# Extra waits before the LayerNorm statistics are gathered in the dense stage (`gather_z`, `gather_d`)

A Trainium2 kernel in raw Bass, reviewed for correctness before it was run.

## The reference

~~~python
import numpy as np
import jax
import jax.numpy as jnp
def _softmax(x, axis=-1):
    return jax.nn.softmax(x, axis=axis)
def _gelu(x):
    return jax.nn.gelu(x, approximate=True)
def _silu(x):
    return jax.nn.silu(x)
def _sigmoid(x):
    return jax.nn.sigmoid(x)
def _layernorm(x, axis=-1, eps=1e-05):
    m = jnp.mean(x, axis=axis, keepdims=True)
    v = jnp.var(x, axis=axis, keepdims=True)
    return (x - m) / jnp.sqrt(v + eps)
def _scatter_add(tgt, idx, src, axis=0):
    return tgt.at[idx].add(src)
def _segment_sum(src, seg, n):
    return jax.ops.segment_sum(src, seg, n)
kernel_name = 'mk_seq_postln_d2_jaxref_r4_dcd784'
def setup_inputs(seed: int=0):
    np.random.seed(seed)
    _w = jnp.asarray
    def _L0_attn_setup():
        import jax, jax.numpy as jnp
        import numpy as np
        DT = 1.0
        N_HEAD = 16
        key = jax.random.key(seed)
        ks = jax.random.split(key, 10)
        B, T, D = (2, 512, 256)
        s = 1.0 / np.sqrt(D)
        return {'x': jax.random.normal(ks[0], (B, T, D), dtype=jnp.float32), 'Wq': jax.random.uniform(ks[1], (D, D), jnp.float32, -s, s), 'bq': jnp.zeros((D,), jnp.float32), 'Wk': jax.random.uniform(ks[2], (D, D), jnp.float32, -s, s), 'bk': jnp.zeros((D,), jnp.float32), 'Wv': jax.random.uniform(ks[3], (D, D), jnp.float32, -s, s), 'bv': jnp.zeros((D,), jnp.float32), 'Wo': jax.random.uniform(ks[4], (D, D), jnp.float32, -s, s), 'bo': jnp.zeros((D,), jnp.float32), 'alpha': jnp.float32(0.01)}
    _L0_attn_in = _L0_attn_setup()
    def _L0_ffn_setup():
        import jax, jax.numpy as jnp
        import numpy as np
        BLOCK = 16
        _GRID = jnp.array([0.0, 0.5, 1.0, 1.5, 2.0, 3.0, 4.0, 6.0], dtype=jnp.float32)
        _MID = jnp.array([0.25, 0.75, 1.25, 1.75, 2.5, 3.5, 5.0], dtype=jnp.float32)
        def fp4_quant_dequant(x):
            shape = x.shape
            xb = x.reshape(shape[:-1] + (shape[-1] // BLOCK, BLOCK))
            scale = jnp.max(jnp.abs(xb), axis=-1, keepdims=True) / 6.0
            scale = jnp.maximum(scale, jnp.float32(1e-12))
            xn = xb / scale
            idx = jnp.searchsorted(_MID, jnp.abs(xn))
            q = _GRID[idx] * jnp.sign(xn) * scale
            return q.reshape(shape)
        def fp4_linear(x, w):
            xq = fp4_quant_dequant(x)
            wq = fp4_quant_dequant(w)
            return jnp.einsum('bsk,nk->bsn', xq, wq)
        key = jax.random.key(seed)
        k1, k2, k3, k4 = jax.random.split(key, 4)
        H, I = (256, 704)
        x = jax.random.normal(k1, (4, 1024, H), dtype=jnp.float32)
        w_gate = jax.random.normal(k2, (I, H), dtype=jnp.float32) * 0.02
        w_up = jax.random.normal(k3, (I, H), dtype=jnp.float32) * 0.02
        w_down = jax.random.normal(k4, (H, I), dtype=jnp.float32) * 0.02
        return {'x': x, 'w_gate': w_gate, 'w_up': w_up, 'w_down': w_down}
    _L0_ffn_in = _L0_ffn_setup()
    def _L1_attn_setup():
        import jax, jax.numpy as jnp
        import numpy as np
        B, T, C = (2, 512, 256)
        H, M = (16, 64)
        D = C // H
        key = jax.random.key(seed)
        ks = jax.random.split(key, 6)
        x = jax.random.normal(ks[0], (B, T, C), dtype=jnp.float32)
        Wqkv = jax.random.normal(ks[1], (3 * C, C), dtype=jnp.float32) / np.sqrt(C)
        bqkv = jax.random.normal(ks[2], (3 * C,), dtype=jnp.float32) * 0.02
        Wout = jax.random.normal(ks[3], (C, C), dtype=jnp.float32) / np.sqrt(C)
        bout = jax.random.normal(ks[4], (C,), dtype=jnp.float32) * 0.02
        proj = jax.random.normal(ks[5], (H, D, M), dtype=jnp.float32) / np.sqrt(D)
        return {'x': x, 'Wqkv': Wqkv, 'bqkv': bqkv, 'Wout': Wout, 'bout': bout, 'proj': proj}
    _L1_attn_in = _L1_attn_setup()
    def _L1_ffn_setup():
        import jax, jax.numpy as jnp
        import numpy as np
        B, S, H, E, K = (2, 512, 256, 8, 2)
        FF = 4 * H
        EPS = 1e-05
        key = jax.random.key(seed)
        ks = jax.random.split(key, 5)
        rn = lambda k, shape, scale: jax.random.normal(k, shape, dtype=jnp.float32) * scale
        return {'x': rn(ks[0], (B, S, H), 1.0), 'router_W': rn(ks[1], (H, E), H ** (-0.5)), 'router_b': jnp.zeros((E,), jnp.float32), 'ln_g': jnp.ones((E, H), jnp.float32), 'ln_b': jnp.zeros((E, H), jnp.float32), 'W1': rn(ks[2], (E, H, FF), H ** (-0.5)), 'b1': jnp.zeros((E, FF), jnp.float32), 'W2': rn(ks[3], (E, FF, H), FF ** (-0.5)), 'b2': jnp.zeros((E, H), jnp.float32)}
    _L1_ffn_in = _L1_ffn_setup()
    _d = {'L0_attn_x': _L0_attn_in['x'], 'L0_attn_Wq': _L0_attn_in['Wq'], 'L0_attn_bq': _L0_attn_in['bq'], 'L0_attn_Wk': _L0_attn_in['Wk'], 'L0_attn_bk': _L0_attn_in['bk'], 'L0_attn_Wv': _L0_attn_in['Wv'], 'L0_attn_bv': _L0_attn_in['bv'], 'L0_attn_Wo': _L0_attn_in['Wo'], 'L0_attn_bo': _L0_attn_in['bo'], 'L0_attn_alpha': _L0_attn_in['alpha'], 'L0_ffn_w_gate': _L0_ffn_in['w_gate'], 'L0_ffn_w_up': _L0_ffn_in['w_up'], 'L0_ffn_w_down': _L0_ffn_in['w_down'], 'L1_attn_Wqkv': _L1_attn_in['Wqkv'], 'L1_attn_bqkv': _L1_attn_in['bqkv'], 'L1_attn_Wout': _L1_attn_in['Wout'], 'L1_attn_bout': _L1_attn_in['bout'], 'L1_attn_proj': _L1_attn_in['proj'], 'L1_ffn_router_W': _L1_ffn_in['router_W'], 'L1_ffn_router_b': _L1_ffn_in['router_b'], 'L1_ffn_ln_g': _L1_ffn_in['ln_g'], 'L1_ffn_ln_b': _L1_ffn_in['ln_b'], 'L1_ffn_W1': _L1_ffn_in['W1'], 'L1_ffn_b1': _L1_ffn_in['b1'], 'L1_ffn_W2': _L1_ffn_in['W2'], 'L1_ffn_b2': _L1_ffn_in['b2']}
    _x0 = _d['L0_attn_x']
    _d['L0_attn_x'] = jax.random.normal(jax.random.fold_in(jax.random.key(seed), 1), (2, 2048, 256), dtype=_x0.dtype)
    del _x0
    return _d
def reference(L0_attn_x, L0_attn_Wq, L0_attn_bq, L0_attn_Wk, L0_attn_bk, L0_attn_Wv, L0_attn_bv, L0_attn_Wo, L0_attn_bo, L0_attn_alpha, L0_ffn_w_gate, L0_ffn_w_up, L0_ffn_w_down, L1_attn_Wqkv, L1_attn_bqkv, L1_attn_Wout, L1_attn_bout, L1_attn_proj, L1_ffn_router_W, L1_ffn_router_b, L1_ffn_ln_g, L1_ffn_ln_b, L1_ffn_W1, L1_ffn_b1, L1_ffn_W2, L1_ffn_b2):
    def _L0_attn_ref(x, Wq, bq, Wk, bk, Wv, bv, Wo, bo, alpha):
        import jax, jax.numpy as jnp
        import numpy as np
        DT = 1.0
        N_HEAD = 16
        B, T, D = x.shape
        H = N_HEAD
        hd = D // H
        scale = hd ** (-0.5)
        q = (x @ Wq.T + bq).reshape(B, T, H, hd)
        k = (x @ Wk.T + bk).reshape(B, T, H, hd)
        v = (x @ Wv.T + bv).reshape(B, T, H, hd)
        scores = jnp.einsum('bqhd,bkhd->bhqk', q, k) * scale
        idx = jnp.arange(T)
        lag = jnp.abs(idx[:, None] - idx[None, :]).astype(jnp.float32)
        decay = jnp.exp(-alpha * lag * DT)
        scores = scores * decay
        attn = jax.nn.softmax(scores, axis=-1)
        out = jnp.einsum('bhqk,bkhd->bqhd', attn, v).reshape(B, T, D)
        return out @ Wo.T + bo
    def _L0_ffn_ref(x, w_gate, w_up, w_down):
        import jax, jax.numpy as jnp
        import numpy as np
        BLOCK = 16
        _GRID = jnp.array([0.0, 0.5, 1.0, 1.5, 2.0, 3.0, 4.0, 6.0], dtype=jnp.float32)
        _MID = jnp.array([0.25, 0.75, 1.25, 1.75, 2.5, 3.5, 5.0], dtype=jnp.float32)
        def fp4_quant_dequant(x):
            shape = x.shape
            xb = x.reshape(shape[:-1] + (shape[-1] // BLOCK, BLOCK))
            scale = jnp.max(jnp.abs(xb), axis=-1, keepdims=True) / 6.0
            scale = jnp.maximum(scale, jnp.float32(1e-12))
            xn = xb / scale
            idx = jnp.searchsorted(_MID, jnp.abs(xn))
            q = _GRID[idx] * jnp.sign(xn) * scale
            return q.reshape(shape)
        def fp4_linear(x, w):
            xq = fp4_quant_dequant(x)
            wq = fp4_quant_dequant(w)
            return jnp.einsum('bsk,nk->bsn', xq, wq)
        gate = fp4_linear(x, w_gate)
        y = fp4_linear(x, w_up)
        h = jax.nn.silu(gate) * y
        return fp4_linear(h, w_down)
    def _L1_attn_ref(x, Wqkv, bqkv, Wout, bout, proj):
        import jax, jax.numpy as jnp
        import numpy as np
        B, T, C = (2, 512, 256)
        H, M = (16, 64)
        D = C // H
        b, t, c = x.shape
        h, d, m = proj.shape
        qkv = x @ Wqkv.T + bqkv
        q, k, v = jnp.split(qkv, 3, axis=-1)
        to_heads = lambda z: z.reshape(b, t, h, d).transpose(0, 2, 1, 3)
        q, k, v = (to_heads(q), to_heads(k), to_heads(v))
        qf, kf, vf = (q.astype(jnp.float32), k.astype(jnp.float32), v.astype(jnp.float32))
        pf = proj.astype(jnp.float32)
        q_prime = jax.nn.relu(jnp.einsum('bhtd,hdm->bhtm', qf, pf))
        k_prime = jax.nn.relu(jnp.einsum('bhtd,hdm->bhtm', kf, pf))
        k_cumsum = jnp.cumsum(k_prime, axis=2)
        kv_prod = jnp.einsum('bhtm,bhtd->bhtmd', k_prime, vf)
        kv_cumsum = jnp.cumsum(kv_prod, axis=2)
        context = jnp.einsum('bhtm,bhtmd->bhtd', q_prime, kv_cumsum)
        norm = jnp.einsum('bhtm,bhtm->bht', q_prime, k_cumsum)
        out = context / (norm[..., None] + 1e-06)
        out = out.astype(x.dtype).transpose(0, 2, 1, 3).reshape(b, t, c)
        return out @ Wout.T + bout
    def _L1_ffn_ref(x, router_W, router_b, ln_g, ln_b, W1, b1, W2, b2):
        import jax, jax.numpy as jnp
        import numpy as np
        B, S, H, E, K = (2, 512, 256, 8, 2)
        FF = 4 * H
        EPS = 1e-05
        logits = x @ router_W + router_b
        w, idx = jax.lax.top_k(logits, K)
        w = jax.nn.softmax(w, axis=-1)
        gates = jnp.einsum('bske,bsk->bse', jax.nn.one_hot(idx, E, dtype=x.dtype), w)
        mu = jnp.mean(x, axis=-1, keepdims=True)
        var = jnp.mean(jnp.square(x - mu), axis=-1, keepdims=True)
        xhat = (x - mu) * jax.lax.rsqrt(var + EPS)
        h = xhat[:, :, None, :] * ln_g + ln_b
        a = jax.nn.gelu(jnp.einsum('bseh,ehf->bsef', h, W1) + b1, approximate=False)
        y = jnp.einsum('bsef,efh->bseh', a, W2) + b2
        y = y + x[:, :, None, :]
        out = jnp.einsum('bseh,bse->bsh', y, gates)
        return out
    x = L0_attn_x
    x = _layernorm(x + _L0_attn_ref(x, L0_attn_Wq, L0_attn_bq, L0_attn_Wk, L0_attn_bk, L0_attn_Wv, L0_attn_bv, L0_attn_Wo, L0_attn_bo, L0_attn_alpha), axis=-1)
    x = _layernorm(x + _L0_ffn_ref(x, L0_ffn_w_gate, L0_ffn_w_up, L0_ffn_w_down), axis=-1)
    x = _layernorm(x + _L1_attn_ref(x, L1_attn_Wqkv, L1_attn_bqkv, L1_attn_Wout, L1_attn_bout, L1_attn_proj), axis=-1)
    x = _layernorm(x + _L1_ffn_ref(x, L1_ffn_router_W, L1_ffn_router_b, L1_ffn_ln_g, L1_ffn_ln_b, L1_ffn_W1, L1_ffn_b1, L1_ffn_W2, L1_ffn_b2), axis=-1)
    return x
_drawn_inputs = setup_inputs
def setup_inputs(seed=0):
    import zlib
    import numpy as np
    out = dict(_drawn_inputs(seed))
    spreads = {'L0_attn_bq': (0.0, 0.8),
     'L0_attn_bk': (0.0, 0.8),
     'L0_attn_bv': (0.0, 0.1),
     'L0_attn_bo': (0.0, 0.1),
     'L1_ffn_router_b': (0.0, 0.1),
     'L1_ffn_ln_g': (1.0, 0.2),
     'L1_ffn_ln_b': (0.0, 0.311),
     'L1_ffn_b1': (0.0, 0.326),
     'L1_ffn_b2': (0.0, 0.1)}
    factors = {'L0_attn_Wq': 8.0, 'L0_attn_Wk': 7.782}
    for name, (base, spread) in spreads.items():
        noise = np.random.default_rng([zlib.crc32(name.encode()), seed]).standard_normal(out[name].shape)
        drawn = base * np.exp(spread * noise) if base else spread * noise
        out[name] = jnp.asarray(drawn.astype(out[name].dtype))
    for name, factor in factors.items():
        out[name] = (out[name] * factor).astype(out[name].dtype)
    return out
~~~

## The kernel before

This version failed with a data race:

~~~text
RaceCondition: Single-core race (core 0)
WRITE(d_mvd) without proper synchronization with prior op READ(d_mvd) which is DVE instruction #5123, but this WRITE is only synchronized with DVE instructions through #5122.
Prior Instruction I-29637 : DVE TensorScalarPtr wait:S[d_dneg]>=14 out=[dt.float32@d_nd_set:[[4, 128], [1, 4]]] in=[dt.float32@d_mvd_set:[[8, 128], [2, 4]], -1, dt.float32@d_rd_set:[[4, 128], [1, 4]]] op0=AluOpType.mult reverse0=False op1=AluOpType.mult reverse1=False apply_transpose=False is_tensor_scalar_addr=False is_scalar_tensor_tensor=True is_tensor_tensor_scan=False negate_second_output=False  update:S[d_dneg]++1
Current Instruction I-29639 : DVE BNStatsAggregate wait:S[d_dbn]>=33 out=[dt.float32@d_mvd_set:[[8, 128], [1, 2]]] in=[dt.float32@d_std_set+24:[[48, 128], [1, 6]]]  update:S[d_dag]++1
~~~

Parts that the change does not touch are left out, as marked.

~~~python
from contextlib import ExitStack
from functools import lru_cache
import concourse.bass as bass
from concourse import mybir
ALU = mybir.AluOpType
ACT = mybir.ActivationFunctionType
AX = mybir.AxisListType
F32 = mybir.dt.float32
BF16 = mybir.dt.bfloat16
I32 = mybir.dt.int32
U32 = mybir.dt.uint32
P = 128
B, T, D = 2, 2048, 256
N = B * T
KC = D // P
NT = N // P
TB = T // P
H, HD = 16, 16
HP = H // 2
PAIRS = B * HP
CH = 512
QB = T // CH
TPC = CH // P
NPART = 3
ROWS = 6 * HD
AUG = 6 * QB
Q_PARTS = (0, 0, 0, 1, 1, 2)
K_PARTS = (0, 1, 2, 0, 1, 0)
RUNS = ((0, 3), (3, 2), (5, 1))
RAW, LEFT, RIGHT, KEY = range(4)
OFF = T - P
TOEP = OFF + T
TINY = 1e-30
VW = 32
WIDE = CH // 2
FROM_ZERO = ("xload0", "xload1", "put", "put0", "put1")
SEMS = {
# ... lines 38 to 41 left out
    "fw_": "load q tr ev",
    "d_": "load0 load1 w xb atr aev y zc zbn zag zroot zneg znorm qa qtr xsev up silu h q tr trev down zd "
          "dbn dag droot dneg dnorm eps",
    "l_": "set2 w rw full readA readV score mask out ot state den inv2 ao zb stat root inv neg norm hstat "
          "hroot hinv hneg hnorm step picked ready put table bounds zeroed wfill2 rows tail",
# ... lines 47 to 51 left out
def open_sems(nc, ctx):
    s = {stage: {n: ctx.enter_context(nc.semaphore(stage + n)) for n in names.split()} for stage, names in SEMS.items()}
# ... lines 54 to 64 left out
def stage_tables(nc, g, a):
    with ExitStack() as ctx:
        s = g["sems"]["t_"]
        c4 = ctx.enter_context(nc.sbuf_tensor("c4", [P, QB * TB], F32))
        w4 = ctx.enter_context(nc.sbuf_tensor("w4", [P, QB * TB], F32))
        wr = ctx.enter_context(nc.sbuf_tensor("wr", [P, QB * TB], F32))
        wp = ctx.enter_context(nc.sbuf_tensor("wp", [P, NPART, QB * TB], BF16))
        wt = ctx.enter_context(nc.sbuf_tensor("wt", [QB * TB, NPART, P], BF16))
        identb = ctx.enter_context(nc.sbuf_tensor("identb", [P, P], BF16))
        ps = ctx.enter_context(nc.psum_tensor("ps_t", [QB * TB, NPART, P], BF16))
# ... lines 75 to 144 left out
def stage_project(nc, g, a):
    with ExitStack() as ctx:
        s = g["sems"]["p_"]
        w = ctx.enter_context(nc.sbuf_tensor("w_qkv", [P, 3, KC, D], F32))
        bv = ctx.enter_context(nc.sbuf_tensor("bv", [P, D], F32))
        xc = ctx.enter_context(nc.sbuf_tensor("xc", [P, 2, KC, CH], F32))
        full = ctx.enter_context(nc.sbuf_tensor("full", [P, 2, 4, CH], F32))
        rest = ctx.enter_context(nc.sbuf_tensor("rest", [P, 4, CH], F32))
        part = ctx.enter_context(nc.sbuf_tensor("part", [P, 2, 4, NPART, CH], BF16))
        vsb = ctx.enter_context(nc.sbuf_tensor("vsb", [P, PAIRS, TB, 2, VW], F32))
        ps = ctx.enter_context(nc.psum_tensor("ps_qk", [P, 2, 2, CH], F32))
        pv = ctx.enter_context(nc.psum_tensor("ps_v", [P, TPC, CH], F32))
# ... lines 157 to 281 left out
UNITS = QB * TB
TILES = 2 * TB * QB
SLOTS = TILES + 1 + QB
SKEW = 26
FIRST = TILES + 1 + SKEW
TURN = 3
BANKS = 3
EARLY = 3
RING = 6
LAG = 4
EXP0, PV0, EV0 = TB, 5, 1
SCORE_ORDER = "doodooodooodoooo"
EXP_ORDER = "oooodooodooodood"
DIAGS = 4
# ... lines 296 to 381 left out
def stage_attention(nc, g, a):
    with ExitStack() as ctx:
        s = g["sems"]["a_"]
        p1 = [ctx.enter_context(nc.sbuf_tensor(f"p1_{i}", [ROWS, 2, 2, T], BF16)) for i in range(2)]
        p2 = [ctx.enter_context(nc.sbuf_tensor(f"p2_{i}", [ROWS + AUG, 2, 4, T], BF16)) for i in range(2)]
        vp = [ctx.enter_context(nc.sbuf_tensor(f"vp_{i}", [P, TB, 2, VW], F32)) for i in range(2)]
        mb = ctx.enter_context(nc.sbuf_tensor("mb", [P, 2, 2, T], F32))
        prob = ctx.enter_context(nc.sbuf_tensor("prob", [P, RING, 2, CH], F32))
        tb = ctx.enter_context(nc.sbuf_tensor("tb", [P, DIAGS, 2, CH], F32))
        ot = ctx.enter_context(nc.sbuf_tensor("ot", [P, WIDE], F32))
        mp = ctx.enter_context(nc.sbuf_tensor("mp", [P, 2, 2 * TB, QB], F32))
        nm = ctx.enter_context(nc.sbuf_tensor("nm", [P, 2 * TB], F32))
        mt = ctx.enter_context(nc.sbuf_tensor("mt", [2 * TB, P], F32))
        mparts = ctx.enter_context(nc.sbuf_tensor("mparts", [2 * TB, NPART, P], BF16))
        rec = ctx.enter_context(nc.sbuf_tensor("rec", [P, 2, 4], F32))
        at = ctx.enter_context(nc.sbuf_tensor("at", [P, 2, TB, 2 * HD], F32))
        ps_s = ctx.enter_context(nc.psum_tensor("ps_s", [P, 2, 2, CH], F32))
        ps_o = ctx.enter_context(nc.psum_tensor("ps_o", [P, 2, WIDE], F32))
        ps_r = ctx.enter_context(nc.psum_tensor("ps_r", [P, BANKS, CH], F32))
# ... lines 401 to 667 left out
BLK = 16
F = 704
WROWS = 2 * F // P
FT = -(-F // P)
LAST = F - (FT - 1) * P
EPS = 1e-5
NUDGE = 1.0 - 2.0 ** -24
MAGIC = 1.5 * 2.0 ** 22
QUANT_STEPS = 9
QSTEPS = ((0, 3), (3, 6), (6, 9), (9, 9))
# ... lines 678 to 701 left out
def stage_dense(nc, g, a):
    with ExitStack() as ctx:
        s, sw = g["sems"]["d_"], g["sems"]["fw_"]
        sb = lambda n, sh, dt=F32: ctx.enter_context(nc.sbuf_tensor("d_" + n, sh, dt))
# ... lines 706 to 720 left out
        ps_u = ctx.enter_context(nc.psum_tensor("ps_du", [P, 3 * CH], F32))
        ps_t = ctx.enter_context(nc.psum_tensor("ps_dt", [P, 2, CH], F32))
        ps_d = ctx.enter_context(nc.psum_tensor("ps_dd", [P, CH], F32))
        ps_y = ctx.enter_context(nc.psum_tensor("ps_dy", [P, CH], F32))
        ps_a = ctx.enter_context(nc.psum_tensor("ps_da", [P, CH], F32))
        ident, x1, wgu, wdn = g["ident"], g["x1"], g["wgu"], g["wdn"]
        cuts = [(0, CH), (CH, 2 * CH), (2 * CH, 2 * F)]
        CHUNKS = B * QB
        FAR = 2 * TPC
        QS = QUANT_STEPS
# ... lines 731 to 735 left out
        with nc.Block() as block:
# ... lines 737 to 805 left out
                    c, t = divmod(i, TPC)
                    pe.wait_ge(s["h"], up_to(i))
                    pe.wait_ge(s["xsev"], up_to(2 * (c + 1)))
                    for kc in range(KC):
                        for lo, hi in cuts:
                            mm = pe.matmul(ps_u[:, lo:hi], xs[:, c % 2, kc, t * P:(t + 1) * P], wgu[:, kc, lo:hi],
                                           start=(kc == 0), stop=(kc == KC - 1), skip_group_check=True)
                    mm.then_inc(s["up"], 1)
                def turn_hidden(i):
                    pe.wait_ge(s["q"], up_to(QS * (i + 1)))
                    pe.wait_ge(s["trev"], up_to(2 * i))
                    for half in range(2):
                        for j in range(FT // 2):
                            f = half * (FT // 2) + j
                            mm = pe.transpose(ps_t[0:rows_of(f), half, j * P:(j + 1) * P], hq[:, i % 2, f * P:f * P + rows_of(f)], ident[:])
                        mm.then_inc(s["tr"], 1)
                def down(i):
                    pe.wait_ge(s["zd"], up_to(i))
                    pe.matmul(ps_d[:, 0:D], ident[:], x1[:, i, :], start=True, stop=False)
                    for f in range(FT):
                        if f % (FT // 2) == 0:
                            pe.wait_ge(s["trev"], up_to(2 * i + f // (FT // 2) + 1))
                        mm = pe.matmul(ps_d[:, 0:D], hT[0:rows_of(f), i % 2, f, :], wdn[0:rows_of(f), f, :],
                                       start=False, stop=(f == FT - 1))
                    mm.then_inc(s["down"], 1)
                pe.wait_ge(s["w"], up_to(32))
                turn_heads(0, 0)
                for k in range(TPC):
                    if k + 1 < TPC:
                        turn_heads(k + 1, 0)
                    out_rows(k, 0)
                for n, (kc, r0, many) in enumerate(gu):
                    pe.wait_ge(sw["q"], up_to(QS))
                    if n >= 5:
                        pe.wait_ge(sw["ev"], up_to(n - 4))
                    for j in range(many):
                        mm = pe.transpose(up_bank(n % 5)[:, j * P:(j + 1) * P],
                                          wn[:, (r0 + j) * D + kc * P:(r0 + j) * D + (kc + 1) * P], ident[:])
                    mm.then_inc(sw["tr"], 1)
                turn_rows(0, TPC)
                pe.wait_ge(sw["ev"], up_to(len(gu)))
                up(0)
                turn_heads(TPC, 1)
                for k in range(TPC, 2 * TPC):
                    if k + 1 < 2 * TPC:
                        turn_heads(k + 1, 1)
                    out_rows(k, 1)
                for f in range(FT):
                    pe.wait_ge(sw["q"], up_to(2 * QS))
                    if f >= 2:
                        pe.wait_ge(sw["ev"], up_to(len(gu) + f - 1))
                    for n in range(KC):
                        mm = pe.transpose(ps_t[0:rows_of(f), f % 2, n * P:(n + 1) * P], wd[:, n * F + f * P:n * F + f * P + rows_of(f)],
                                          ident[:])
                    mm.then_inc(sw["tr"], 1)
                pe.wait_ge(sw["ev"], up_to(len(gu) + FT))
                for i in range(NT):
                    c, t = divmod(i, TPC)
                    turned = min(CHUNKS, c + 1 + (t == TPC - 1))
                    if t == TPC - 1 and c + 1 < CHUNKS:
                        turn_rows(c + 1, min(NT, i + FAR))
                    if i + FAR < NT:
                        turn_heads(i + FAR, turned)
                    if t < TPC - 1 and i + 1 < NT:
                        up(i + 1)
                    if i:
                        turn_hidden(i - 1)
                    if i + FAR < NT:
                        out_rows(i + FAR, turned)
                    if t == TPC - 1 and i + 1 < NT:
                        up(i + 1)
                    if i:
                        down(i - 1)
                turn_hidden(NT - 1)
                down(NT - 1)
            @block.scalar
            def _(act):
                def heads(k):
                    act.wait_ge(s["atr"], up_to(k + 1))
                    act.wait_ge(s["y"], up_to(max(0, k - 1)))
                    act.activation(aT[:, k % 2], ps_a[:, 0:D].rearrange("p (c n) -> p c n", c=KC), ACT.Copy).then_inc(s["aev"], 1)
                def kept(k):
                    c, t = divmod(k, TPC)
                    act.wait_ge(s["y"], up_to(k + 1))
                    if c >= 2:
                        act.wait_ge(s["znorm"], up_to((c - 1) * TPC))
                    act.activation(z[:, c % 2, t, :], ps_y[:, 0:D], ACT.Copy).then_inc(s["zc"], 1)
                def root_z(c):
                    act.wait_ge(s["zag"], up_to((c + 1) * TPC))
                    act.activation(rz[:].unsqueeze(2), mvz[:, :, 1:2], ACT.Sqrt, bias=eps[:, 0:1]).then_inc(s["zroot"], 1)
                def root_d(c):
                    act.wait_ge(s["dag"], up_to((c + 1) * TPC))
                    act.activation(rd[:].unsqueeze(2), mvd[:, :, 1:2], ACT.Sqrt, bias=eps[:, 0:1]).then_inc(s["droot"], 1)
                def norm_z(c):
                    act.wait_ge(s["zneg"], up_to(2 * c + 2))
                    for t in range(TPC):
                        act.activation(x1[:, c * TPC + t, :], z[:, c % 2, t, :], ACT.Identity, bias=nz[:, t:t + 1],
                                       scale=rz[:, t:t + 1]).then_inc(s["znorm"], 1)
                def norm_d(c):
                    act.wait_ge(s["dneg"], up_to(2 * c + 2))
                    for t in range(TPC):
                        act.activation(x1[:, c * TPC + t, :], zd[:, c % 2, t, :], ACT.Identity, bias=nd[:, t:t + 1],
                                       scale=rd[:, t:t + 1]).then_inc(s["dnorm"], 1)
                def rows(c):
                    for kc in range(KC):
                        act.wait_ge(s["qtr"], up_to(2 * c + kc + 1))
                        if c >= 2:
                            act.wait_ge(s["up"], up_to((c - 1) * TPC))
                        act.activation(xs[:, c % 2, kc, :], (ps_y if kc else ps_a)[:], ACT.Copy).then_inc(s["xsev"], 1)
                def silu(i):
                    act.wait_ge(s["up"], up_to(i + 1))
                    act.wait_ge(s["h"], up_to(max(0, i - 1)))
                    act.activation(sg[:, i % 2], ps_u[:, 0:F], ACT.Silu).then_inc(s["silu"], 1)
                def hidden(i):
                    k = FT // 2
                    for half in range(2):
                        act.wait_ge(s["tr"], up_to(2 * i + half + 1))
                        act.wait_ge(s["down"], up_to(max(0, i - 1)))
                        for j0, j1, w in ([(0, k, P)] if half == 0 else [(0, k - 1, P), (k - 1, k, LAST)]):
                            ins = act.activation(hT[0:w, i % 2, half * k + j0:half * k + j1, :],
                                                 ps_t[0:w, half, j0 * P:j1 * P].rearrange("p (j n) -> p j n", n=P), ACT.Copy)
                        ins.then_inc(s["trev"], 1)
                def summed(i):
                    c, t = divmod(i, TPC)
                    act.wait_ge(s["down"], up_to(i + 1))
                    if c >= 2:
                        act.wait_ge(s["dnorm"], up_to((c - 1) * TPC))
                    act.activation(zd[:, c % 2, t, :], ps_d[:, 0:D], ACT.Copy).then_inc(s["zd"], 1)
                act.wait_ge(s["eps"], up_to(1))
                heads(0)
                for k in range(TPC):
                    if k + 1 < TPC:
                        heads(k + 1)
                    kept(k)
                root_z(0)
                norm_z(0)
                for n, (kc, r0, many) in enumerate(gu):
                    act.wait_ge(sw["tr"], up_to(n + 1))
                    dst = wgu[:, kc, :].rearrange("k (n j) -> k j n", j=WROWS)[:, r0:r0 + many, :]
                    act.activation(dst, up_bank(n % 5)[:, 0:many * P].rearrange("p (j n) -> p j n", n=P), ACT.Copy).then_inc(sw["ev"], 1)
                rows(0)
                silu(0)
                heads(TPC)
                for k in range(TPC, 2 * TPC):
                    if k + 1 < 2 * TPC:
                        heads(k + 1)
                    kept(k)
                for f in range(FT):
                    act.wait_ge(sw["tr"], up_to(len(gu) + f + 1))
                    act.activation(wdn[0:rows_of(f), f, :], ps_t[0:rows_of(f), f % 2, 0:D], ACT.Copy).then_inc(sw["ev"], 1)
                for i in range(NT):
                    c, t = divmod(i, TPC)
                    if t == 0:
                        if c + 1 < CHUNKS:
                            root_z(c + 1)
                        if c >= 2:
                            root_d(c - 2)
                        if c + 1 < CHUNKS:
                            norm_z(c + 1)
                    if t == TPC - 1 and c + 1 < CHUNKS:
                        rows(c + 1)
                    if i + FAR < NT:
                        heads(i + FAR)
                    if t < TPC - 1 and i + 1 < NT:
                        silu(i + 1)
                    if i:
                        hidden(i - 1)
                    if i + FAR < NT:
                        kept(i + FAR)
                    if t == TPC - 1 and i + 1 < NT:
                        silu(i + 1)
                    if t == 0 and c >= 2:
                        norm_d(c - 2)
                    if i:
                        summed(i - 1)
                hidden(NT - 1)
                summed(NT - 1)
                for c in range(CHUNKS - 2, CHUNKS):
                    root_d(c)
                    norm_d(c)
                act.wait_ge(s["dnorm"], up_to(NT))
            @block.vector
            def _(dve):
                def weigh(k, which):
                    n = KC * F if which else WROWS * D
                    if k == 0:
                        dve.wait_ge(sw["load"], up_to(48 if which else 32))
                    x = wd if which else wn
                    quantize_step(dve, sw["q"], QS * which, k, x[:], x[:], wsc[:, 0, 0:n // BLK], wsc[:, 1, 0:n // BLK],
                                  vw[:, 0:n], mw[:, 0:n])
                def stats_z(k):
                    c, t = divmod(k, TPC)
                    dve.wait_ge(s["zc"], up_to(k + 1))
                    dve.bn_stats(stz[:, t, :], z[:, c % 2, t, :]).then_inc(s["zbn"], 1)
                def stats_d(i):
                    c, t = divmod(i, TPC)
                    dve.wait_ge(s["zd"], up_to(i + 1))
                    dve.bn_stats(std[:, c % 2, t, :], zd[:, c % 2, t, :]).then_inc(s["dbn"], 1)
                def gather_z(c):
                    dve.wait_ge(s["zbn"], up_to((c + 1) * TPC))
                    for t in range(TPC):
                        dve.bn_aggr(mvz[:, t, :], stz[:, t, :]).then_inc(s["zag"], 1)
                def gather_d(c):
                    dve.wait_ge(s["dbn"], up_to((c + 1) * TPC))
                    for t in range(TPC):
                        dve.bn_aggr(mvd[:, t, :], std[:, c % 2, t, :]).then_inc(s["dag"], 1)
                def invert_z(c):
                    dve.wait_ge(s["zroot"], up_to(c + 1))
                    dve.reciprocal(rz[:], rz[:]).then_inc(s["zneg"], 1)
                    dve.wait_ge(s["zneg"], up_to(2 * c + 1))
                    dve.scalar_tensor_tensor(nz[:].unsqueeze(2), mvz[:, :, 0:1], -1.0, rz[:].unsqueeze(2), ALU.mult,
                                             ALU.mult).then_inc(s["zneg"], 1)
                def invert_d(c):
                    dve.wait_ge(s["droot"], up_to(c + 1))
                    dve.reciprocal(rd[:], rd[:]).then_inc(s["dneg"], 1)
                    dve.wait_ge(s["dneg"], up_to(2 * c + 1))
                    dve.scalar_tensor_tensor(nd[:].unsqueeze(2), mvd[:, :, 0:1], -1.0, rd[:].unsqueeze(2), ALU.mult,
                                             ALU.mult).then_inc(s["dneg"], 1)
                def quantize_rows(c, k):
                    if k == 0:
                        dve.wait_ge(s["znorm"], up_to((c + 1) * TPC))
                        dve.wait_ge(s["qa"], up_to(QS * c))
                    if k == QS - 1:
                        dve.wait_ge(s["qtr"], up_to(2 * c))
                    rows = x1[:, c * TPC:(c + 1) * TPC, :].rearrange("p t d -> p (t d)")
                    quantize_step(dve, s["qa"], QS * c, k, rows, xq[:], asc[:, 0], asc[:, 1], va[:], ma[:])
                def quantize_hidden(i, k):
                    if k == QS - 1:
                        dve.wait_ge(s["tr"], up_to(2 * max(0, i - 1)))
                    quantize_step(dve, s["q"], QS * i, k, h[:], hq[:, i % 2], fsc[:, 0], fsc[:, 1], vf[:], mf[:])
                for k in range(3):
                    weigh(k, 0)
                for k in range(TPC):
                    stats_z(k)
                gather_z(0)
                for k in range(3, 6):
                    weigh(k, 0)
                invert_z(0)
                for k in range(6, QS):
                    weigh(k, 0)
                for k in range(QS):
                    quantize_rows(0, k)
                for k in range(QS):
                    weigh(k, 1)
                for k in range(TPC, 2 * TPC):
                    stats_z(k)
                for i in range(NT):
                    c, t = divmod(i, TPC)
                    dve.wait_ge(s["silu"], up_to(i + 1))
                    dve.wait_ge(s["q"], up_to(QS * i))
                    dve.tensor_tensor(h[:], sg[:, i % 2], ps_u[:, F:2 * F], ALU.mult).then_inc(s["h"], 1)
                    if i >= 2:
                        stats_d(i - 2)
                    if i and i - 1 + FAR < NT:
                        stats_z(i - 1 + FAR)
                    if t == 0 and c + 1 < CHUNKS:
                        gather_z(c + 1)
                    if t == 0 and c >= 2:
                        gather_d(c - 2)
                    dve.wait_ge(s["h"], up_to(i + 1))
                    for k in range(QS):
                        quantize_hidden(i, k)
                        if k == 4 and t == 0:
                            if c + 1 < CHUNKS:
                                invert_z(c + 1)
                            if c >= 2:
                                invert_d(c - 2)
                    if c + 1 < CHUNKS:
                        for k in range(*QSTEPS[t]):
                            quantize_rows(c + 1, k)
                stats_d(NT - 2)
                stats_d(NT - 1)
                for c in range(CHUNKS - 2, CHUNKS):
                    gather_d(c)
                    invert_d(c)
E = 8
SLOT_TILES = 2 * NT + E - 1
TABLE = SLOT_TILES + 4
XS = 4
M = 64
HG = 4
NG = H // HG
RB = 4
SEL = HG * VW
PAIR = 2 * M
RG = 4
def head_of(grp, i):
    return HP * (grp // 2) + grp % 2 + 2 * i
NCH = B * QB
NB = NCH // B
FF = 4 * D
FK = FF // P
COLS = E * (FK + 2 * KC)
BIG = 3.0e38
REGION = N + P
ROW = D + 8
BASE_COL, PICK_COL = D, D + 1
def ring_items():
    head = lambda c: [(c, "xT", kc, "A") for kc in range(KC)] + [(c, "qk", i, "A") for i in range(4)]
    items = head(0)
    for c in range(NCH):
        items += [(c, "v", i, "V") for i in range(2)]
        items += [(c, "pq", i, "AV"[i % 2]) for i in range(HP)]
        items += [(c, "pk", i, "AV"[i % 2]) for i in range(HP)]
        items += [(c, "pt", i, "AV"[i % 2]) for i in range(2 * TPC)]
        for t in range(TPC):
            if c and t == 2:
                items += [(c - 1, "logit", 0, "V")]
            items += [(c, "delta", t, "V"), (c, "sel", t, "V")]
            if c and t == 1:
                items += [(c - 1, "rT", kc, "A") for kc in range(KC)]
            if c and t == 3:
                items += [(c - 1, "count", 0, "V")]
        if c + 1 < NCH:
            items += head(c + 1)
        items += [(c, "aT", kc, "AV"[kc]) for kc in range(KC)]
        items += [(c, "w", i, "V") for i in range(2)]
    items += [(NCH, "cols", 0, "V")]
    items += [(NCH - 1, "rT", kc, "A") for kc in range(KC)]
    items += [(NCH - 1, "logit", 0, "V"), (NCH - 1, "count", 0, "V")]
    return items
def tiles_of(c):
    return slice(c * TPC, (c + 1) * TPC)
def pick_first(dve, step, x, rev, m, t, out):
    step(dve.tensor_reduce(m, x, AX.X, ALU.max))
    step(dve.tensor_tensor(out, x, m.unsqueeze(2).broadcast_to([P, TPC, E]), ALU.is_equal))
    step(dve.tensor_tensor(out, out, rev, ALU.mult))
    step(dve.tensor_reduce(t, out, AX.X, ALU.min))
    step(dve.tensor_tensor(out, out, t.unsqueeze(2).broadcast_to([P, TPC, E]), ALU.is_equal))
def first_tokens(w):
    return [w["pt"][:, 2 + i // 2, (1 + i % 2) * ROW:(2 + i % 2) * ROW] for i in range(XS)]
def stage_linear_router(nc, g, a, w):
    with ExitStack() as ctx:
        s = g["sems"]["l_"]
        sb = lambda n, sh, dt=F32: ctx.enter_context(nc.sbuf_tensor("l_" + n, sh, dt))
        wqkv = sb("wqkv", [P, KC, 3 * D])
        wout = sb("wout", [P, KC, D])
        bd = sb("bd", [P, KC, HP * M])
        bqk = sb("bqk", [P, 4])
        bv = sb("bv", [P, D])
        bo = sb("bo", [P, D])
        eps = sb("eps", [P, 1])
        tri = sb("tri", [P, P])
        ones = sb("ones", [P, P])
        xT = sb("xT", [P, KC, CH])
        qkT = sb("qkT", [P, 4, CH])
        v = sb("v", [P, TPC, H, VW])
        pq = sb("pq", [P, HP, CH])
        pk = w["w1"][:].rearrange("p a k (r n) -> p (a k r) n", n=CH)
        pt = w["pt"]
        sm = sb("sm", [P, 2, HG, P])
        ot = sb("ot", [P, NG, P])
        state = sb("state", [P, HP, 2 * VW])
        den = sb("den", [P, 2, H])
        ao = sb("ao", [P, TPC, D])
        aT = sb("aT", [P, KC, CH])
        z = sb("z", [P, TPC, D])
        st = sb("st", [P, TPC, 6])
        mv = sb("mv", [P, TPC, 2])
        rstd = sb("rstd", [P, TPC])
        neg = sb("neg", [P, TPC])
        rw = sb("rw", [P, KC, E])
        rb = sb("rb", [P, E])
        hst = sb("hst", [P, TPC, 6])
        hmv = sb("hmv", [P, TPC, 2])
        hrstd = sb("hrstd", [P, TPC])
        hneg = sb("hneg", [P, TPC])
        xh = sb("xh", [P, TPC, ROW])
        first = sb("first", [P, NT])
        rev = sb("rev", [P, TPC, E])
        lg = sb("lg", [P, TPC, E])
        l2 = sb("l2", [P, TPC, E])
        oh = sb("oh", [P, 2, TPC, E])
        mk = sb("mk", [P, TPC, E])
        cum = sb("cum", [P, TPC + 1, E])
        pick = sb("pick", [P, 2, TPC])
        run = sb("run", [P, E])
        region = sb("region", [P, E])
        at = sb("at", [P, TPC, E])
        at2 = sb("at2", [P, 2, TPC, E])
        placef = sb("placef", [P, 2, TPC])
        place = sb("place", [P, 2, 2, TPC], U32)
        runi = sb("runi", [P, E], I32)
        padi = sb("padi", [P, E], I32)
        pad = sb("pad", [P, E])
        end = [sb("end0", [P, E]), sb("end1", [P, E])]
        shift = sb("shift", [P, E + 1])
        dshift = sb("dshift", [P, E])
        edge, past = (pt[:, i, 0:TABLE * E].rearrange("p (j e) -> p j e", e=E) for i in range(2))
        zrow, rows = pt[:, 2, 0:ROW], pt[0:COLS, 3, 0:P]
        xs = first_tokens(w)
        owner = pt[:, 0, TABLE * E:TABLE * (E + 1)]
        ps_r = ctx.enter_context(nc.psum_tensor("ps_lr", [P, RB, CH], F32))
        ps_s = ctx.enter_context(nc.psum_tensor("ps_ls", [P, 2, HG, P], F32))
        ps_o = ctx.enter_context(nc.psum_tensor("ps_lo", [P, 2, CH], F32))
        ident, x1 = g["ident"], g["x1"]
        items = ring_items()
        slot = {(c, k, i): n for n, (c, k, i, _) in enumerate(items)}
        reader_of = lambda n: items[n][3]
        reads_upto = lambda n: sum(1 for *_, e in items[:n + 1] if e == reader_of(n))
        SCATTERS = 16 * 2 * TPC
        with nc.Block() as block:
            @block.gpsimd
            def _(pool):
                for n in ("biased", "act", "down"):
# ... lines 1211 to 1680 left out
def stage_experts(nc, g, a, w):
    with ExitStack() as ctx:
        s = g["sems"]["e_"]
        sb = lambda n, sh, dt=F32: ctx.enter_context(nc.sbuf_tensor("e_" + n, sh, dt))
# ... lines 1685 to 1693 left out
        ps_x = ctx.enter_context(nc.psum_tensor("ps_ex", [P, CH], F32))
        ps_u = ctx.enter_context(nc.psum_tensor("ps_eu", [P, 2, FK, P], F32))
        ps_d = ctx.enter_context(nc.psum_tensor("ps_ed", [P, CH], F32))
        ps_f = ctx.enter_context(nc.psum_tensor("ps_ef", [P, 2, CH], F32))
        ident = g["ident"]
        UP0 = 1
        READS = KC + 1
# ... lines 1701 to 1713 left out
        TWOS = NT // 2
        AHEAD, SUMS = 4, 6
# ... lines 1716 to 1730 left out
        LOOPS, REST = divmod(SLOT_TILES, XS)
# ... lines 1732 to 1981 left out
def post_ln_stack(nc, inputs, out):
    a = dict(inputs, out=out)
    with ExitStack() as ctx:
        g = {"sems": open_sems(nc, ctx)}
        def sbuf(where, name, shape, dt=F32):
            g[name] = where.enter_context(nc.sbuf_tensor(name, shape, dt))
        def dram(name, shape, dt=F32):
            g[name] = nc.dram_tensor(name + "_scratch", shape, dt, kind="Internal").ap()
# ... lines 1990 to 2018 left out
        with ExitStack() as experts:
            w = {n: experts.enter_context(nc.sbuf_tensor("moe_" + n, [P] + sh, F32)) for n, sh in (
# ... lines 2021 to 2023 left out
def kernel(**inputs):
# ... lines 2025 to 2045 left out
    for name, value in laid.items():
        value = _np.ascontiguousarray(value)
        arrays[f"in_{name}_dram"] = value
        args[name] = nc.dram_tensor(f"in_{name}_dram", value.shape, _mybir.dt.from_np(value.dtype), kind="ExternalInput").ap()
    out = nc.dram_tensor("out_0_dram", flat.shape, _mybir.dt.float32, kind="ExternalOutput").ap()
# ... lines 2051 to 2054 left out
~~~

## The change

The LayerNorm tiles `mvz` and `mvd` hold mean and variance for one chunk and are reused by the next chunk. `invert_z` and `invert_d` read the means on the Vector engine, and the next gather's `bn_aggr` then overwrites them. The change makes each gather wait until both increments of every earlier chunk's inversion have arrived, so the old means have been consumed before the new ones are written. No engine gets new work and no buffer grows.

~~~diff
--- before.py
+++ after.py
@@ -1002,12 +1002,14 @@
                     dve.wait_ge(s["zd"], up_to(i + 1))
                     dve.bn_stats(std[:, c % 2, t, :], zd[:, c % 2, t, :]).then_inc(s["dbn"], 1)
                 def gather_z(c):
                     dve.wait_ge(s["zbn"], up_to((c + 1) * TPC))
+                    dve.wait_ge(s["zneg"], up_to(2 * c))
                     for t in range(TPC):
                         dve.bn_aggr(mvz[:, t, :], stz[:, t, :]).then_inc(s["zag"], 1)
                 def gather_d(c):
                     dve.wait_ge(s["dbn"], up_to((c + 1) * TPC))
+                    dve.wait_ge(s["dneg"], up_to(2 * c))
                     for t in range(TPC):
                         dve.bn_aggr(mvd[:, t, :], std[:, c % 2, t, :]).then_inc(s["dag"], 1)
                 def invert_z(c):
                     dve.wait_ge(s["zroot"], up_to(c + 1))
~~~

## The check

The check is the build for the chip, then a run in the instruction-level simulator with its race detector on. The run must end, and the outputs must be finite and agree with the reference within bounds. The ways it can end:

A. it passes
B. a data race: two accesses to the same memory (SBUF, PSUM or DRAM) that nothing orders, a PSUM bank conflict among them
C. a semaphore race: a wait that different increments can meet, or an increment or clear that is not ordered with a wait and can change what the wait sees
D. deadlock or hang: instructions wait on each other for ever, whether the build finds the cycle, the simulator stops, or the run times out
E. NaN or inf turns up in an output or on the way
F. wrong values: finite, but they differ from the reference by more than the check allows
G. a read of memory that was never written or still holds another tile's data, or an access out of bounds
H. the build refuses the kernel: no space, an operand or instruction that the hardware rules do not allow, or a check of the builder such as low-precision accumulation
I. the chip stops the program with an error

## The review, before the run

**The new waits.** The reported pair is `invert_d(6)` reading `mvd` and `gather_d(7)` writing it, back to back in the closing loop. Each `invert_d` raises `dneg` twice. `gather_d(7)` now waits `up_to(14)`, which is the increment of the `scalar_tensor_tensor` in `invert_d(6)`, so that pair is ordered. The message shows `>=14` for `up_to(13)`, so `up_to` adds one. `up_to(0)` in `gather_z(0)` and `gather_d(0)` has the same form as existing waits such as `up_to(i)` in `up(0)`.

**Deadlock.** All waited increments come from earlier DVE instructions.
- `gather_z(c+1)` at i=4c needs 2(c+1) of `zneg`. `invert_z(c)` ran at k==4 of the previous chunk, or in the prologue for c=0.
- `gather_d(c-2)` needs 2(c-2), given by `invert_d(0..c-3)`.
- No cycle arises.

**Other hazards on `mvd`, `rd`, `nd` in DVE.**
- `root_d(6)` reads `mvd` on ACT. DVE saw its `droot` before `invert_d(6)`, so `gather_d(7)` is safe against it.
- The in-place `reciprocal` of `rd` in `invert_d(7)` follows the new `dneg` wait, so it is ordered with the earlier DVE read of `rd`.
- The write of `nd` in `invert_d(7)` follows `droot` from `root_d(7)`, which lies after `norm_d(6)` in ACT order.

**The same hazard on ACT.** The detector does not order same-engine accesses on DVE by program order alone; it flagged two neighbouring DVE instructions. The closing loop on ACT is:

`for c in range(CHUNKS - 2, CHUNKS): root_d(c); norm_d(c)`

- `norm_d(6)` reads `rd[:, t:t+1]` as `scale` in four activations. `root_d(7)` then writes all of `rd[:]`.
- The only wait of `root_d(7)` is `act.wait_ge(s["dag"], up_to((c + 1) * TPC))`, which is 32 increments.
- The last of these come from `gather_d(7)`. Its knowledge of ACT comes from `zd` (`summed(31)`, before `norm_d(6)`) and from `droot` (`root_d(6)`, also before `norm_d(6)`).
- The new `dneg` wait adds nothing, since `invert_d(6)` itself depends only on `root_d(6)`.
- Nothing between `norm_d(6)` and `root_d(7)` waits for `dnorm` 28. ACT is therefore synchronised only through `root_d(6)`, and the four reads of `rd` come after it.

**Why earlier chunks did not show it.** After `norm_d(c-2)` at i=4c, the next trip's `summed(4c)` waits `dnorm` at (c-1)*TPC, which covers those reads. For `root_d(6)` this is `summed(28)` waiting 24, which covers `norm_d(5)`. For z, `rows(c)` waits `qtr`, which depends on `quantize_rows` and hence on `znorm`. Only the closing pair has no such step. The explicit `dnorm` wait in `summed`, although `norm_d` already precedes it on the same engine, suggests that ACT needs own-engine waits too.

The old run stopped at `gather_d(7)`, and `root_d(7)` needs that gather's `dag`. The old report could not have shown this second pair.

**Checked and safe.**
- `zd` reuse is held by `dnorm`, and `z` reuse by `znorm`.
- `std` is double-buffered by `c % 2`.
- `x1` is overwritten by `norm_d` only after `down`, through `summed`.
- Shapes, dtypes and numerics are unchanged.

The least trustworthy place is `root_d(7)` directly after `norm_d(6)`. A fix would be a `dnorm` wait at c*TPC in `root_d`. The router and experts stages come after the old stopping point, and most of their code is not shown.

Chances: A 13%, B 79%, C 2%, D 1%, E 1%, F 2%, G 1%, H 1%, I 0%.

Forecast: B

## The result

The version failed with a data race.

~~~text
RaceCondition: Single-core race (core 0)
WRITE(d_rd) without proper synchronization with prior op READ(d_rd) which is Activation instruction #1768, but this WRITE is only synchronized with Activation instructions through #1767.
Prior Instruction I-28461 : ACT Activation wait:S[d_dneg]>=15 out=[dt.float32@x1_set+6144:[[8192, 128], [1, 256]]] in=[dt.float32@d_zd_set:[[2048, 128], [1, 256]], dt.float32@d_nd_set:[[4, 128], [1, 1]], dt.float32@d_rd_set:[[4, 128], [1, 1]], 0] func=ActivationFunctionType.Identity  update:S[d_dnorm]++1
Current Instruction I-28466 : ACT Activation wait:S[d_dag]>=33 out=[dt.float32@d_rd_set:[[4, 128], [1, 4]]] in=[dt.float32@d_mvd_set+1:[[8, 128], [2, 4]], dt.float32@d_eps_set:[[1, 128], [1, 1]], 1, 0] func=ActivationFunctionType.Sqrt  update:S[d_droot]++1
~~~

## The repair

A later version passed the same check. Against the failing version:

~~~diff
--- before.py
+++ after.py
@@ -886,21 +886,23 @@
                     act.activation(aT[:, k % 2], ps_a[:, 0:D].rearrange("p (c n) -> p c n", c=KC), ACT.Copy).then_inc(s["aev"], 1)
                 def kept(k):
                     c, t = divmod(k, TPC)
                     act.wait_ge(s["y"], up_to(k + 1))
                     if c >= 2:
                         act.wait_ge(s["znorm"], up_to((c - 1) * TPC))
                     act.activation(z[:, c % 2, t, :], ps_y[:, 0:D], ACT.Copy).then_inc(s["zc"], 1)
                 def root_z(c):
                     act.wait_ge(s["zag"], up_to((c + 1) * TPC))
+                    act.wait_ge(s["znorm"], up_to(c * TPC))
                     act.activation(rz[:].unsqueeze(2), mvz[:, :, 1:2], ACT.Sqrt, bias=eps[:, 0:1]).then_inc(s["zroot"], 1)
                 def root_d(c):
                     act.wait_ge(s["dag"], up_to((c + 1) * TPC))
+                    act.wait_ge(s["dnorm"], up_to(c * TPC))
                     act.activation(rd[:].unsqueeze(2), mvd[:, :, 1:2], ACT.Sqrt, bias=eps[:, 0:1]).then_inc(s["droot"], 1)
                 def norm_z(c):
                     act.wait_ge(s["zneg"], up_to(2 * c + 2))
                     for t in range(TPC):
                         act.activation(x1[:, c * TPC + t, :], z[:, c % 2, t, :], ACT.Identity, bias=nz[:, t:t + 1],
                                        scale=rz[:, t:t + 1]).then_inc(s["znorm"], 1)
                 def norm_d(c):
                     act.wait_ge(s["dneg"], up_to(2 * c + 2))
                     for t in range(TPC):
~~~

## Which parts matter

Each of these was run through the same check:

- only the part of the repair at lines 895 to 895 (from `act.activation(rz[:].unsqueeze(2), mvz[:, :, 1:2], ACT.Sqrt, bias=eps[`) of the failing version: failed with a data race, as before
- only the part of the repair at lines 898 to 898 (from `act.activation(rd[:].unsqueeze(2), mvd[:, :, 1:2], ACT.Sqrt, bias=eps[`) of the failing version: passed the check

## Why

The fault is in the closing loop on the scalar engine: `for c in range(CHUNKS - 2, CHUNKS):` runs `root_d(c)` and `norm_d(c)`. CHUNKS is 8, so the order is `root_d(6)`, `norm_d(6)`, `root_d(7)`, `norm_d(7)`. `rd` has one copy for all chunks. `norm_d(6)` reads it in four activations through `scale=rd[:, t:t+1]`, and `root_d(7)` then writes all of `rd[:]`. Its only wait is `act.wait_ge(s["dag"], up_to((c + 1) * TPC))`.

The message names this pair. `up_to` adds one on these semaphores. The prior instruction waits `S[d_dneg]>=15`, which is `up_to(2 * 6 + 2)`. It writes at `x1_set+6144`, which is tile 24 of 256 elements, so c = 6 and t = 0. The current instruction waits `S[d_dag]>=33`, which is `up_to((7 + 1) * 4)`, so it is `root_d(7)`.

The `dag` wait carries too little knowledge of the scalar engine.
- `gather_d(7)` raises the last four counts of `dag`. Before it, the vector engine learned of the scalar engine through `zd`, last raised by `summed(31)`, and through `droot` from `root_d(6)`.
- Both precede `norm_d(6)` in scalar order.
- The new wait `dve.wait_ge(s["dneg"], up_to(2 * c))` adds only `invert_d(6)`, which itself waits for `root_d(6)`.
- No vector line shown in this stage waits on `dnorm`.

So `root_d(7)` is ordered only up to the activation just before `norm_d(6)`. By code order that is the `Sqrt` of `root_d(6)`, which fits "through #1767" with the unordered read at #1768. The detector did not accept the engine's own program order here.

Earlier chunks are covered. `norm_d(c-2)` runs at trip 4c, and `summed(4c)` in the next trip waits `dnorm` at (c-1)*TPC before the next `root_d`. The closing loop has no such step.

The change did remove the earlier report. The `dneg` wait ordered `gather_d(7)` after the read in `invert_d(6)`, and the run moved on. `root_d(7)` needs the `dag` counts of `gather_d(7)`, so the first report came before this pair could be checked.

The line that repairs it is `act.wait_ge(s["dnorm"], up_to(c * TPC))` in `root_d`. For c = 7 it waits for 28 increments, which are all of `norm_d(0)` to `norm_d(6)`. These come earlier in the same queue, so no cycle arises. The part run with this line alone passed. It is a true ordering of the reads before the write, not a way around the check.

The matching `znorm` wait in `root_z` has nothing to do with the fault. Alone it still failed with a data race, and the kernel passes without it. The shown code says why. `gather_z(c+1)` raises `zag` after `quantize_rows(c, 0)` has waited `znorm` at (c+1)*TPC on the vector engine. `root_z(c+1)` waits on that `zag`, so it already knows that `norm_z(c)` is done.

The added `zneg` wait in `gather_z` does not look needed either. The version before the change ran without it, and its report came at `gather_d(7)`, which follows every `gather_z` in vector order. In the shown code `quantize_rows(c, 0)` waits on `znorm` before `gather_z(c+1)`, and `norm_z(c)` raises that only after its wait on the `zneg` of `invert_z(c)`. No run of the repaired kernel without the wait is shown.

## On a chip

Nothing shown settles whether this does harm on a chip. The Trainium skill's ScalarE activation page has back-to-back ACTIVATEs overlapping, and its VectorE page measures stale same-engine reads after a write. No page measures a ScalarE write that overtakes an earlier activation's read of its scale operand, so on this evidence only the checker is known to object.

## The review in hindsight

The review was right in letter, buffer and instruction pair. The deciding step was to leave the edited lines and ask the same question of the other engine. It listed the latest sources from which `gather_d(7)` knows about the scalar engine, and found that "Nothing between `norm_d(6)` and `root_d(7)` waits for `dnorm` 28." It also saw that the old run had stopped too early to show this pair. The fix it proposed, a `dnorm` wait at c*TPC in `root_d`, is the line that passed alone.

One argument could have been firmer. For z it leaned on `rows(c)` and `qtr`, which pass through `turn_rows`, whose body is left out. The shown lines give a shorter proof: `quantize_rows(c, 0)` waits on `znorm` before `gather_z(c+1)` raises `zag`. The conclusion that z is safe was right, as the part runs confirm.

## What to carry to other kernels

When a race report on a single-copy buffer is fixed with one wait, look for the same reuse on every other engine that touches the small tiles beside it; the detector stops at its first report and hides those behind it. For each overwrite, list which wait or explicit drain tells the writer that the last reads are done, even when reader and writer are both compute instructions of the scalar engine or both of the vector engine, since this detector does not accept program order alone there. Check prologues and closing loops separately, because a wait that covers the steady loop by way of another helper may be missing there.
